# A change to a kernel

A Trainium2 kernel in raw Bass. Each change is traced through the code before it is run; then its result is given, and at the end why.

## The kernel

This version passes the check below. Parts that the changes do not touch are left out, as marked.

~~~python
import concourse.bass as bass
from concourse import mybir
from contextlib import ExitStack
def moe_block(nc, x, w_qkv, w_out, decay_param, router_w, router_b, gate_w, up_w, down_w,
              shared_gate_w, shared_up_w, shared_down_w, out):
    f32, f16, i32, u32 = mybir.dt.float32, mybir.dt.float16, mybir.dt.int32, mybir.dt.uint32
    ALU = mybir.AluOpType
    ACT = mybir.ActivationFunctionType
    AX = mybir.AxisListType
    P = 128
    NB, S, H = x.shape
    T = NB * S
    NT = T // P
    TS = S // P
    HC = H // P
    HEADS = decay_param.shape[0]
    D = H // HEADS
    E, I, _ = gate_w.shape
    K = 4
    LN_EPS = 1e-5
    DEN_EPS = 1e-6
    IC = I - P
    GU = 2 * I
    GUW = HC * 2 * GU
    DNW = 4 * H
    EW = GUW + DNW
    NE = E + 1
    PREP = 3
    EARLY = PREP * NB
    ROUTED = T * K // P + E
    TILES = ROUTED + NT
    ROUND = 4
    SCALE = 1.8
    xv = x.rearrange("b (j p) h -> b p j h", p=P)
    ctx = ExitStack()
    with ctx:
        def sb(name, shape, dt):
            return ctx.enter_context(nc.sbuf_tensor(name, shape, dt))
        def ps(name, shape, dt=f32):
            return ctx.enter_context(nc.psum_tensor(name, shape, dt))
        def sem(name):
            return ctx.enter_context(nc.semaphore(name))
        xn2_dram = nc.dram_tensor("xn2_scratch", [T, 2 * H], f16, kind="Internal").ap()
        TERMS = K + 1
        y_dram = nc.dram_tensor("y_scratch", [T * TERMS + ROUTED * P, H], f32, kind="Internal").ap()
# ... lines 46 to 50 left out
        W = sb("W", [P, NE * EW], f16)
        LATE = (NE - EARLY) * EW // 2
        late = W[:, EARLY * EW:NE * EW].bitcast(f32)
        ARENA = 8960
        arena = sb("arena", [P, ARENA], f32)[:, :]
        def carver(region, size):
            at = [0]
            def carve(words):
                a = at[0]
                at[0] += words
                assert at[0] <= size, (at[0], size)
                return region[:, a:at[0]]
            return carve
        carve = carver(late, LATE)
        xnT = carve(HC * S).rearrange("p (c t) -> p c t", c=HC)
        wqkv_sb = carve(HC * 3 * H).rearrange("p (c n) -> p c n", c=HC)
        wout_sb = carve(HC * H).rearrange("p (c n) -> p c n", c=HC)
        kv = [carve(S) for _ in range(HC)]
        kphi = [carve(S) for _ in range(HC)]
        qks = [carve(S) for _ in range(HC)]
        qphi = [carve(S) for _ in range(HC)]
        ksum = [carve(S) for _ in range(HC)]
        kvsum = [carve(S) for _ in range(HC)]
        attn_words = carve(HC * S)
        attnT = attn_words.rearrange("p (c t) -> p c t", c=HC)
        rden_rows = attn_words.rearrange("p (j h) -> p j h", j=TS)
        xn = carve(TS * H).rearrange("p (j h) -> p j h", j=TS)
        blockones_at = carve(P)
        rden = carve(TS * HEADS)
        carve = carver(arena, ARENA)
        gu_nat = carve(PREP * 3 * H).rearrange("p (e m h) -> p e m h", e=PREP, m=3)
        dn_nat = carve(PREP * HC * (I + IC)).rearrange("p (e c i) -> p e c i", e=PREP, c=HC)
        x_sb = [carve(TS * H).rearrange("p (j h) -> p j h", j=TS) for _ in range(2)]
        x1_sb = carve(TS * H).rearrange("p (j h) -> p j h", j=TS)
        xn2 = x1_sb
        xn2_split = carve(TS * H).bitcast(f16).rearrange("p (j s h) -> p j s h", j=TS, s=2)
        xT2 = [carve(H).bitcast(f16).rearrange("p (s c t) -> p s c t", s=2, c=HC) for _ in range(2)]
        STAGED = PREP * (3 * H + HC * (I + IC))
        carve = carver(arena[:, STAGED:], ARENA - STAGED)
        chosen = [carve(E * NT // 2).bitcast(f16) for _ in range(K)]
        dest = carve(E * NT)
        picked = carve(E * NT)
        wide = [carve(2 * H) for _ in range(2)]
        carve = carver(arena[:, STAGED:], K * E * NT // 2)
        lo_hot = [carve(K * P).rearrange("p (k s) -> p k s", k=K) for _ in range(2)]
        DVE_HOT = K - 1
        hi_hot = [carve(ROUTED) for _ in range(DVE_HOT)]
        last_hi_hot = [carve(ROUTED) for _ in range(2)]
        carve = carver(arena, ARENA)
# ... lines 100 to 118 left out
        idx8 = sb("idx8", [P, TS, 8], u32)
        zero = sb("zero", [P, 1], f32)
        carrier = sb("carrier", [P, 1], f32)
        eps = sb("eps", [P, TS], f32)
# ... lines 123 to 127 left out
        before = sb("before", [P, P], f16)
# ... lines 129 to 154 left out
        stats = [sb(f"stats{n}", [P, TS, 6], f32) for n in range(2)]
        mv = [sb(f"mv{n}", [P, TS, 2], f32) for n in range(2)]
        vare = [sb(f"vare{n}", [P, TS], f32) for n in range(2)]
        rstd = [sb(f"rstd{n}", [P, TS], f32) for n in range(2)]
        blockones = blockones_at
        head_sums = blockones.rearrange("p (h d) -> p h d", d=D)[:, :, 0]
# ... lines 161 to 169 left out
        psG = [psK, psQ]
        psA = [psV, psT[2]]
        psY = [psD[:, 0, 0:H], psD[:, 1, 0:H]]
        consts_loaded = sem("consts_loaded")
        wattn_loaded = sem("wattn_loaded")
        x_loaded = [sem(f"x_loaded{n}") for n in range(2)]
        residual_loaded = sem("residual_loaded")
        wstage_loaded = sem("wstage_loaded")
        x1_stored = sem("x1_stored")
        xn2_stored = sem("xn2_stored")
        setup_pool = sem("setup_pool")
        consts_made = sem("consts_made")
        setup_mm = sem("setup_mm")
        setup_act = sem("setup_act")
        setup_dve = sem("setup_dve")
        ln_stats = [sem(f"ln_stats{n}") for n in range(2)]
        ln_aggr = [sem(f"ln_aggr{n}") for n in range(2)]
        ln_vare = [sem(f"ln_vare{n}") for n in range(2)]
        ln_rstd = [sem(f"ln_rstd{n}") for n in range(2)]
        xn_ready = sem("xn_ready")
        xn_transposed = sem("xn_transposed")
        xnT_ready = sem("xnT_ready")
        k_ready, q_ready, v_ready = sem("k_ready"), sem("q_ready"), sem("v_ready")
        k_acted, q_acted = sem("k_acted"), sem("q_acted")
        kphi_done, kv_done, ksum_done = sem("kphi_done"), sem("kv_done"), sem("ksum_done")
        qphi_done, kvsum_done = sem("qphi_done"), sem("kvsum_done")
        qks_done, qkv_done = sem("qks_done"), sem("qkv_done")
        den_ready = sem("den_ready")
        den_clipped, den_inverted = sem("den_clipped"), sem("den_inverted")
        rden_spread, rden_turned = sem("rden_spread"), sem("rden_turned")
        attn_done = sem("attn_done")
        proj_ready = sem("proj_ready")
        x1_done = sem("x1_done")
        xn2_ready = sem("xn2_ready")
        hi_done = sem("hi_done")
        split_done = sem("split_done")
        xn2_transposed = sem("xn2_transposed")
# ... lines 207 to 238 left out
        R_ROUNDS, S_ROUNDS = ROUTED // ROUND, NT // ROUND
        ALL_ROUNDS = R_ROUNDS + S_ROUNDS
        def kind_of(tile, i, kind):
            if kind:
                return kind
            return None if tile < 0 or tile >= TILES else "routed" if tile < ROUTED else "shared"
        def rounds(eng, do):
            do(0, None)
            do(1, None)
            with eng.Fori(2, R_ROUNDS - 2) as i:
                do(i, "routed")
            do(R_ROUNDS - 2, None)
            do(R_ROUNDS - 1, None)
            do(R_ROUNDS, None)
            do(R_ROUNDS + 1, None)
            with eng.Fori(R_ROUNDS + 2, ALL_ROUNDS - 1) as i:
                do(i, "shared")
            do(ALL_ROUNDS - 1, None)
            do(ALL_ROUNDS, None)
        class Step:
            def __init__(self, b, parity, half, before=True, now=True, after=True):
                self.b, self.parity, self.half = b, parity, half
                self.before, self.now, self.after = before, now, after
        def steps(eng, do):
            do(Step(0, 0, 0, before=False))
            with eng.Fori(0, (NB - 2) // 2) as i:
                do(Step(2 * i + 1, 1, i))
                do(Step(2 * i + 2, 0, i + 1))
            do(Step(NB - 1, (NB - 1) % 2, (NB - 1) // 2, after=False))
            do(Step(NB, NB % 2, NB // 2, now=False, after=False))
        def wait_apart(eng, semaphore, value):
            eng.wait_ge(semaphore, value)
            nc.vector.memset(carrier[:, :], 0.0)
        SLOTS = [("prep", n) for n in range(3)] + [("xn", c) for c in range(HC)] + [("prep", n) for n in range(3, 6)] \
            + [("xn2", j) for j in range(TS)] + [("prep", n) for n in range(6, 9)]
        assert len(SLOTS) == 15
        def bank_of(kind, n):
            return psT[SLOTS.index((kind, n)) % 3]
        def evacuated(kind, n, b):
            if kind == "prep":
                return prep_lo, 9 * b + n + 1
            if kind == "xn2":
                return xT2_ready, TS * (b - 1) + n + 1
            return xnT_ready, HC * (b + 1) + n + 1
        def there(kind, st):
            return {"prep": True, "xn2": st.before, "xn": st.after}[kind]
        def wait_bank(eng, kind, n, st):
            slot = SLOTS.index((kind, n))
            for s in range(slot - 3, -1, -3):
                if there(SLOTS[s][0], st):
                    eng.wait_ge(*evacuated(*SLOTS[s], st.b))
                    return
            if st.before:
                eng.wait_ge(*evacuated(*SLOTS[slot % 3 + len(SLOTS) - 3], st.b - 1))
            elif slot % 3 < HC:
                eng.wait_ge(*evacuated("xn", slot % 3, -1))
        def load_experts(eng, which):
            routed = PREP if which is not None else E % PREP
            if which is None:
                which = bass.ds(E - routed, routed)
            for src, dst in ((gate_w[which, 0:P], gu_nat[:, 0:routed, 0]), (gate_w[which, P:I], gu_nat[0:IC, 0:routed, 1]),
                             (up_w[which, 0:P - IC], gu_nat[IC:P, 0:routed, 1]), (up_w[which, P - IC:I], gu_nat[:, 0:routed, 2])):
                eng.dma_start(dst, src.rearrange("e p h -> p e h")).then_inc(wstage_loaded, 16)
            for q in range(routed):
                eng.dma_start(dn_nat[:, q, :, 0:I], down_w[which][q:q + 1].rearrange("e (c p) i -> p (e c) i", p=P)).then_inc(wstage_loaded, 16)
            if routed < PREP:
                for src, dst in ((shared_gate_w[0:P], gu_nat[:, routed, 0]), (shared_gate_w[P:I], gu_nat[0:IC, routed, 1]),
                                 (shared_up_w[0:P - IC], gu_nat[IC:P, routed, 1]), (shared_up_w[P - IC:I], gu_nat[:, routed, 2])):
                    eng.dma_start(dst, src).then_inc(wstage_loaded, 16)
                eng.dma_start(dn_nat[:, routed, :, 0:I], shared_down_w.rearrange("(c p) i -> p c i", p=P)).then_inc(wstage_loaded, 16)
        WSTAGE = 16 * (4 + PREP)
        LATE_STEPS = range(NB + 1, -(-NE // PREP))
        LAST_WSTAGE = WSTAGE * LATE_STEPS[-1] + WSTAGE + 16 * 4
        def staged(b):
            return LAST_WSTAGE if isinstance(b, int) and b == LATE_STEPS[-1] else WSTAGE * b + WSTAGE
        WS = 256.0
        @block.sync
        def _(sp):
            def sp_round(i, kind):
                def tokens(c):
                    t = ROUND * i + c
                    if kind_of(t + ROUND, i, kind) == "shared":
                        sp.wait_ge(x_turned, t + 1)
                        sp.dma_start(xg[c], xn2_tiles[bass.ds(t + ROUND - ROUTED, 1)].rearrange("o p h -> p (o h)")).then_inc(xs_loaded[c], 16)
                def given(c):
                    t = ROUND * i + c
                    if kind_of(t, i, kind) == "shared":
                        if not first:
                            sp.wait_ge(o_done, t - ROUND - ROUTED + 1)
                        sp.dma_start(terms[c], y_v[bass.ds(t - ROUTED, 1)].rearrange("o p k h -> p (o k) h")).then_inc(terms_loaded[c], 16)
                def result(c):
                    t = ROUND * i + c
                    if kind_of(t - ROUND, i, kind) == "shared":
                        j = t - ROUND - ROUTED
                        sp.wait_ge(o_done, j + 1)
                        sp.dma_start(out_tiles[bass.ds(j, 1)].rearrange("o p h -> p (o h)"), o_sb[c]).then_inc(out_stored[c], 16)
# ... lines 335 to 347 left out
                if isinstance(i, int) and i == ALL_ROUNDS:
                    for c in range(ROUND):
                        sp.wait_ge(out_stored[c], 16 * S_ROUNDS)
            sp.dma_start(x_sb[0], xv[0]).then_inc(x_loaded[0], 16)
            sp.dma_start(wqkv_sb, w_qkv.rearrange("(c p) n -> p c n", p=P)).then_inc(wattn_loaded, 16)
            sp.dma_start(x_sb[1], xv[1]).then_inc(x_loaded[1], 16)
            load_experts(sp, bass.ds(0, PREP))
            def step(st):
# ... lines 356 to 377 left out
        def w_halves(e, part):
            off = 2 * part * GU if part < HC else GUW
            width = GU if part < HC else 2 * H
            return W[:, bass.ds(e * EW + off, width)], W[:, bass.ds(e * EW + off + width, width)], width
        @block.gpsimd
        def _(pool):
# ... lines 384 to 386 left out
            nc.gpsimd.memset(mhalf[:, :], -0.5).then_inc(consts_made, 1)
            nc.gpsimd.memset(zero[:, :], 0.0).then_inc(consts_made, 1)
            nc.gpsimd.memset(eps[:, :], LN_EPS).then_inc(consts_made, 1)
            pool.wait_ge(setup_pool, 2)
            nc.gpsimd.affine_select(out=ident32[:, :], in_=ident32[:, :], compare_op=ALU.not_equal, fill=1.0,
                                    base=0, pattern=[[-1, P]], channel_multiplier=1).then_inc(consts_made, 1)
            hv = headsel.rearrange("p (h d) -> p h d", d=D)
            nc.gpsimd.affine_select(out=hv, in_=hv, compare_op=ALU.not_equal, fill=1.0,
                                    base=0, pattern=[[-1, HEADS], [0, D]], channel_multiplier=1).then_inc(consts_made, 1)
            pool.wait_ge(consts_made, 6)
            nc.gpsimd.tensor_copy(ident16[:, :], ident32[:, :]).then_inc(consts_made, 1)
            nc.gpsimd.iota(iota_i[:, :], [[1, ROUTED]], base=0, channel_multiplier=0).then_inc(setup_pool, 1)
# ... lines 399 to 402 left out
            nc.gpsimd.iota(gtab[:, 0:K * NT], [[P, K * NT]], base=P, channel_multiplier=1).then_inc(setup_pool, 1)
            pool.wait_ge(setup_pool, 6)
            nc.gpsimd.tensor_copy(iota_e[:, :], iota_i[:, 0:E]).then_inc(route_made, 1)
            nc.gpsimd.tensor_copy(iota_s[:, :], iota_i[:, :]).then_inc(route_made, 1)
# ... lines 407 to 412 left out
            def hold(semaphore, value):
                if not isinstance(value, int):
                    value = pool.to_reg(value)
                    pool.wait_ge(route_made, 9)
                pool.wait_ge(semaphore, value)
            def pool_round(i, kind):
                for c in range(ROUND):
# ... lines 420 to 422 left out
                        gather(c)
                    if kind_of(t - ROUND, i, kind) == "routed":
                        hold(scur_done, t - ROUND + 1)
                        nc.gpsimd.indirect_dma_start(y_dram[:, :], bass.IndirectOffsetOnAxis(ap=scur[:, c:c + 1], axis=0), y_sb[c], None).then_inc(y_stored[c], 16)
                for c in range(ROUND):
                    t = ROUND * i + c
                    if kind_of(t - 1, i, kind) == "shared":
                        j, r = t - 1 - ROUTED, (c - 1) % ROUND
                        pool.wait_ge(terms_scaled, j + 1)
                        nc.gpsimd.tensor_tensor(terms[r][:, 1:3], terms[r][:, 1:3], terms[r][:, 3:5], ALU.add).then_inc(pairs_added, 1)
                        pool.wait_ge(pairs_added, j + 1)
                        nc.gpsimd.tensor_tensor(terms[r][:, 1], terms[r][:, 1], terms[r][:, 2], ALU.add).then_inc(terms_added, 1)
            def gather(c):
                nc.gpsimd.indirect_dma_start(xg[c], None, xn2_dram[:, :], bass.IndirectOffsetOnAxis(ap=gcur[:, c:c + 1], axis=0)).then_inc(xg_loaded[c], 16)
            def root(n, b):
                pool.wait_ge(ln_aggr[n], TS * b + TS)
                nc.gpsimd.tensor_tensor(vare[n][:, :], mv[n][:, :, 1], eps[:, :], ALU.add).then_inc(ln_vare[n], 1)
                pool.wait_ge(ln_vare[n], b + 1)
                nc.gpsimd.tensor_tensor(rstd[n][:, :], vare[n][:, :], mhalf[:, :], ALU.pow).then_inc(ln_rstd[n], 1)
            def double_tail(b):
                pool.wait_ge(wstage_loaded, staged(b))
                nc.gpsimd.tensor_tensor(dn_nat[:, :, :, I:I + IC], dn_nat[:, :, :, P:I],
                                        zero[:, :].unsqueeze(1).unsqueeze(1).to_broadcast([P, PREP, HC, IC]), ALU.add).then_inc(tail_doubled, 1)
            def k_sum_product(b, c):
                pool.wait_ge(qphi_done, HC * b + c + 1)
                pool.wait_ge(ksum_done, HC * b + c + 1)
                nc.gpsimd.tensor_tensor(qks[c], qphi[c], ksum[c], ALU.mult).then_inc(qks_done, 1)
            def kv_sum_product(b, c):
                pool.wait_ge(kvsum_done, HC * b + c + 1)
                nc.gpsimd.tensor_tensor(kvsum[c], qphi[c], kvsum[c], ALU.mult).then_inc(qkv_done, 1)
            def step(st):
                b = st.b
                if st.after:
                    root(0, b + 1)
                if st.now:
                    k_sum_product(b, 0)
                double_tail(b)
                if st.before:
# ... lines 461 to 463 left out
                if st.before:
                    pool.wait_ge(hi_done, b)
                    nc.gpsimd.tensor_tensor(xn2_split[:, :, 1], xn2, xn2_split[:, :, 0], ALU.subtract).then_inc(split_done, 1)
                if st.now:
                    k_sum_product(b, 1)
                    kv_sum_product(b, 1)
            root(0, 0)
            steps(pool, step)
            for b in LATE_STEPS:
                double_tail(b)
                for n in range(9):
                    m = 9 * b + n
                    hi, lo, width = w_halves(PREP * b + n // 3, n % 3)
                    pool.wait_ge(prep_hi, m + 1)
                    nc.gpsimd.tensor_tensor(lo, wide[m % 2][:, 0:width], hi, ALU.subtract).then_inc(prep_lo, 1)
            pool.wait_ge(xn2_stored, 16 * NB)
            pool.wait_ge(prep_transposed, 9 * (LATE_STEPS[-1] + 1))
            hold(gcur_done, 1)
            for c in range(ROUND):
                gather(c)
            rounds(pool, pool_round)
        @block.scalar
        def _(act):
            act.dma_start(decay_in[:, :], decay_param.rearrange("(h o) -> h o", o=1)).then_inc(consts_loaded, 16)
            act.dma_start(rb_row[:, :], router_b.rearrange("(o e) -> o e", o=1)).then_inc(consts_loaded, 16)
            act.dma_start(rw_nat, router_w).then_inc(consts_loaded, 16)
            act.dma_start(wout_sb, w_out.rearrange("(c p) n -> p c n", p=P)).then_inc(wattn_loaded, 16)
            act.wait_ge(setup_mm, 1)
            nc.scalar.activation(decay[:, :], psK[:, 0:HC], ACT.Exp, scale=-1.0).then_inc(setup_act, 1)
            nc.scalar.activation(blockones, psQ[:, 0:P], ACT.Copy).then_inc(setup_act, 1)
            nc.scalar.activation(rb[:, :], psV[:, 0:E], ACT.Copy).then_inc(setup_act, 1)
            nc.scalar.activation(rwT[:, :, 0, :], psD[:, 0, 0:HC * E].rearrange("p (c e) -> p c e", c=HC), ACT.Copy).then_inc(setup_act, 1)
            def act_round(i, kind):
                for c in range(ROUND):
                    t = ROUND * i + c
                    if kind_of(t, i, kind):
                        act.wait_ge(gu_ready, t + 1)
                        nc.scalar.activation(gate[c % 2], psG[c % 2][:, 0:I], ACT.Silu, scale=1 / WS).then_inc(silu_done, 1)
                    if kind_of(t - 1, i, kind):
                        u = (c - 1) % 2
                        act.wait_ge(a_turned, t)
                        nc.scalar.activation(aT_hi[u], psA[u][:, 0:P], ACT.Copy).then_inc(aT_hi_done, 1)
                        nc.scalar.activation(aT_tail[u][0:IC], psA[u][0:IC, P:2 * P], ACT.Copy).then_inc(aT_hi_done, 1)
                    if kind_of(t - 2, i, kind) == "routed":
                        u = c % 2
                        y = (c - 2) % ROUND
                        act.wait_ge(y_ready, t - 1)
                        if kind or t - 2 >= ROUND:
                            act.wait_ge(y_stored[y], 16 * (i if c >= 2 else i - 1))
                        nc.scalar.activation(y_sb[y], psY[u], ACT.Copy, scale=1 / WS).then_inc(y_done, 1)
                        nc.scalar.activation(scur[:, y:y + 1], stab[:, bass.ds(t - 2, 1)], ACT.Copy).then_inc(scur_done, 1)
                    if kind_of(t - 1, i, kind) == "shared":
                        j, r = t - 1 - ROUTED, (c - 1) % ROUND
                        act.wait_ge(terms_loaded[r], 16 * ((i if c >= 1 else i - 1) - R_ROUNDS + 1))
                        for k in range(1, K):
                            last = nc.scalar.activation(terms[r][:, k], terms[r][:, k], ACT.Copy, scale=share[:, bass.ds(j, 1), k])
                        last.then_inc(terms_scaled, 1)
            def xn_out(b):
                for c in range(HC):
                    act.wait_ge(xn_transposed, HC * b + c + 1)
                    nc.scalar.activation(xnT[:, c, :], bank_of("xn", c)[:, :], ACT.Copy).then_inc(xnT_ready, 1)
            def prep_out(b, n):
                act.wait_ge(prep_transposed, 9 * b + n + 1)
                dst, _, width = w_halves(PREP * b + n // 3, n % 3)
                nc.scalar.activation(dst, bank_of("prep", n)[:, 0:width], ACT.Copy, scale=WS).then_inc(prep_hi, 1)
            def k_parts(b, c):
                act.wait_ge(k_ready, HC * b + c + 1)
                nc.scalar.activation(kv[c], psK[:, :], ACT.Exp)
                nc.scalar.activation(kphi[c], psK[:, :], ACT.Relu).then_inc(k_acted, 1)
            def q_parts(b, c):
                act.wait_ge(q_ready, HC * b + c + 1)
                nc.scalar.activation(qks[c], psQ[:, :], ACT.Exp)
                nc.scalar.activation(qphi[c], psQ[:, :], ACT.Relu).then_inc(q_acted, 1)
            def step(st):
                b = st.b
                if st.before and st.after:
                    act.wait_ge(xn_ready, TS * b)
                    act.dma_start(x_sb[1 - st.parity], xv[bass.ds(b + 1, 1)].rearrange("o p j h -> p (o j) h")).then_inc(x_loaded[1 - st.parity], 16)
                if st.now:
                    k_parts(b, 0)
                if st.before:
                    act.wait_ge(den_inverted, b)
                    nc.scalar.activation(attn_words.rearrange("p (n d) -> p n d", d=D), rden[:, :].unsqueeze(2).to_broadcast([P, TS * HEADS, D]), ACT.Copy).then_inc(rden_spread, 1)
                if st.now:
                    q_parts(b, 0)
                    k_parts(b, 1)
                prep_out(b, 0)
                if st.now:
                    q_parts(b, 1)
                prep_out(b, 1)
                if st.before:
                    act.wait_ge(xn2_ready, TS * b)
                    if not st.now:
                        act.wait_ge(xn2_stored, 16 * (b - 1))
                    nc.scalar.activation(xn2_split[:, :, 0], xn2, ACT.Copy).then_inc(hi_done, 1)
                prep_out(b, 2)
                if st.after:
                    xn_out(b + 1)
                prep_out(b, 3)
                prep_out(b, 4)
                prep_out(b, 5)
                if st.before:
                    for j in range(TS):
                        act.wait_ge(xn2_transposed, TS * (b - 1) + j + 1)
                        nc.scalar.activation(xT2[j % 2].rearrange("p s c t -> p (s c t)"),
                                             bank_of("xn2", j)[:, 0:H].bitcast(f16), ACT.Copy).then_inc(xT2_ready, 1)
                for n in range(6, 9):
                    prep_out(b, n)
            xn_out(0)
            steps(act, step)
            act.wait_ge(share_shifted, 1)
            nc.scalar.activation(share[:, :, :], share[:, :, :], ACT.Exp).then_inc(share_exp, 1)
            def late_out(b, n):
                m = 9 * b + n
                hi, _, width = w_halves(PREP * b + n // 3, n % 3)
                act.wait_ge(prep_transposed, m + 1)
                if m >= 9 * LATE_STEPS[0] + 2:
                    act.wait_ge(prep_lo, m - 1)
                nc.scalar.activation(wide[m % 2][:, 0:width], psT[n % 3][:, 0:width], ACT.Copy, scale=WS)
                nc.scalar.activation(hi, psT[n % 3][:, 0:width], ACT.Copy, scale=WS).then_inc(prep_hi, 1)
            def hot(j, parity):
                k = K - 1
                if not (isinstance(j, int) and j < 2):
                    act.wait_ge(placed, K * j - K)
                nc.scalar.activation(last_hi_hot[parity], iota_s[:, :], ACT.Abs, bias=minus_hi[:, k, bass.ds(j, 1)]).then_inc(distances, 1)
                act.wait_ge(distances, j + 1)
                nc.scalar.activation(last_hi_hot[parity], last_hi_hot[parity], ACT.Relu, bias=number[:, bass.ds(K * j + k, 1)],
                                     scale=minus_number[:, bass.ds(K * j + k, 1)]).then_inc(act_hot_done, 1)
            for n in range(9):
                late_out(LATE_STEPS[0], n)
            act.wait_ge(slots_ready, 2)
            hot(0, 0)
            for n in range(9):
                hot(n + 1, (n + 1) % 2)
                late_out(LATE_STEPS[1], n)
            with act.Fori(5, NT // 2) as i:
                hot(2 * i, 0)
                hot(2 * i + 1, 1)
            rounds(act, act_round)
        @block.vector
        def _(dve):
            def norm_stats(n, src, b):
                for j in range(TS):
                    nc.vector.bn_stats(stats[n][:, j], src[:, j]).then_inc(ln_stats[n], 1)
                wait_apart(dve, ln_stats[n], TS * b + TS)
                for j in range(TS):
                    nc.vector.bn_aggr(mv[n][:, j], stats[n][:, j]).then_inc(ln_aggr[n], 1)
            dve.wait_ge(x_loaded[0], 16)
            norm_stats(0, x_sb[0], 0)
            dve.wait_ge(setup_act, 4)
            nc.vector.tensor_scalar(decay[:, :], decay[:, :], 1.0, None, ALU.add).then_inc(setup_dve, 1)
            nc.vector.tensor_tensor(rwT[:, :, 1, :], psD[:, 0, 0:HC * E].rearrange("p (c e) -> p c e", c=HC),
                                    rwT[:, :, 0, :], ALU.subtract).then_inc(setup_dve, 1)
            dve.wait_ge(setup_dve, 2)
            nc.vector.memset(logits[:, :, :], 0.0).then_inc(logits_done, 1)
            nc.vector.reciprocal(decay[:, :], decay[:, :]).then_inc(setup_dve, 1)
            dve.wait_ge(setup_dve, 3)
            def norm(n, dst, src, b, done):
                dve.wait_ge(ln_rstd[n], b + 1)
                for j in range(TS):
                    nc.vector.tensor_scalar(dst[:, j], src[:, j], mv[n][:, j, 0:1], rstd[n][:, j:j + 1],
                                            ALU.subtract, ALU.mult).then_inc(done, 1)
            def phi(b, c):
                n = HC * b + c
                dve.wait_ge(k_acted, n + 1)
                nc.vector.scalar_tensor_tensor(kphi[c], kv[c], 1.0, kphi[c], ALU.min, ALU.add).then_inc(kphi_done, 1)
                dve.wait_ge(q_acted, n + 1)
                nc.vector.scalar_tensor_tensor(qphi[c], qks[c], 1.0, qphi[c], ALU.min, ALU.add).then_inc(qphi_done, 1)
                dve.wait_ge(kphi_done, n + 1)
                nc.vector.tensor_tensor_scan(ksum[c], decay[:, c:c + 1].to_broadcast([P, S]), kphi[c], 0.0, ALU.mult, ALU.add).then_inc(ksum_done, 1)
            def k_times_v(b, c):
                dve.wait_ge(v_ready, HC * b + c + 1)
                if not (isinstance(b, int) and b == 0):
                    dve.wait_ge(attn_done, HC * b)
                nc.vector.tensor_tensor(kv[c], psV[:, :], kphi[c], ALU.mult).then_inc(kv_done, 1)
            def kv_sum(b, c):
                dve.wait_ge(kv_done, HC * b + c + 1)
                nc.vector.tensor_tensor_scan(kvsum[c], decay[:, c:c + 1].to_broadcast([P, S]), kv[c], 0.0, ALU.mult, ALU.add).then_inc(kvsum_done, 1)
            def prep_out(b, n):
                dve.wait_ge(prep_hi, 9 * b + n + 1)
                hi, dst, width = w_halves(PREP * b + n // 3, n % 3)
                nc.vector.scalar_tensor_tensor(dst, bank_of("prep", n)[:, 0:width], WS, hi, ALU.mult, ALU.subtract).then_inc(prep_lo, 1)
            def step(st):
                b = st.b
                if st.before:
# ... lines 649 to 651 left out
                    nc.vector.reciprocal(rden[:, :], rden[:, :]).then_inc(den_inverted, 1)
                if st.after:
                    dve.wait_ge(x_loaded[1 - st.parity], 16 * ((st.half if st.parity == 0 else st.half + 1) + 1))
                    norm_stats(0, x_sb[1 - st.parity], b + 1)
                if st.before:
                    for c in range(HC):
                        if c == 0:
                            dve.wait_ge(rden_turned, b)
                            dve.wait_ge(qkv_done, HC * b)
                        nc.vector.tensor_tensor(attnT[:, c, :], kvsum[c], psD[:, c, :], ALU.mult).then_inc(attn_done, 1)
                if st.now:
                    phi(b, 0)
                    k_times_v(b, 0)
                if st.before:
                    for h in range(2):
                        if h == 0:
                            dve.wait_ge(residual_loaded, 16 * b)
                        dve.wait_ge(proj_ready, 2 * (b - 1) + h + 1)
                        nc.vector.tensor_tensor(x1_sb[:, 2 * h:2 * h + 2], psD[:, h, :].rearrange("p (j h) -> p j h", h=H),
                                                x1_sb[:, 2 * h:2 * h + 2], ALU.add).then_inc(x1_done, 1)
                    dve.wait_ge(x1_done, 2 * b)
                    norm_stats(1, x1_sb, b - 1)
                if st.after:
                    dve.wait_ge(xn_transposed, HC * b + HC)
                    norm(0, xn, x_sb[1 - st.parity], b + 1, xn_ready)
                if st.now:
                    kv_sum(b, 0)
                prep_out(b, 0)
                if st.before:
                    dve.wait_ge(x1_stored, 16 * b)
                    norm(1, xn2, x1_sb, b - 1, xn2_ready)
                for n in range(1, 6):
                    prep_out(b, n)
                if st.now:
                    phi(b, 1)
                    k_times_v(b, 1)
                    kv_sum(b, 1)
                if st.before:
                    dve.wait_ge(logits_ready, TS * b)
                    nc.vector.tensor_tensor(logits[:, :, :], psD[:, 0, 0:TS * E].rearrange("p (j e) -> p j e", e=E),
                                            rb[:, :].unsqueeze(1).to_broadcast([P, TS, E]), ALU.add).then_inc(logits_done, 1)
                for n in range(6, 9):
                    prep_out(b, n)
# ... lines 695 to 705 left out
            def link(instruction):
                links[0] += 1
                instruction.then_inc(chain, 1)
                dve.wait_ge(chain, links[0])
            def dispatch():
# ... lines 711 to 715 left out
                link(v.tensor_copy(share_sum[:, :], topv[:, :, 0]))
                v.tensor_tensor(share[:, :, :], topv[:, :, :], share_sum[:, :].unsqueeze(2).to_broadcast([P, NT, K]), ALU.subtract).then_inc(share_shifted, 1)
                for k in range(K):
                    v.tensor_tensor(chosen[k].rearrange("p (e j) -> p e j", e=E), topi[:, :, k].unsqueeze(1).to_broadcast([P, E, NT]),
                                    iota_e[:, :].unsqueeze(2).to_broadcast([P, E, NT]), ALU.is_equal).then_inc(chosen_done, 1)
                dve.wait_ge(ranks_ready, 1)
                link(v.tensor_tensor_scan(dest, one[:, :].to_broadcast([P, E * NT]), psD[:, :, :].rearrange("p a b -> p (a b)"), 0.0, ALU.mult, ALU.add))
                dest_v = dest.rearrange("p (e j) -> p e j", e=E)
                v.memset(seen[:, 0:1], 0.0)
                link(v.tensor_copy(seen[:, 1:E], dest_v[:, 0:E - 1, NT - 1]))
                link(v.tensor_tensor(counts[:, :], dest_v[:, :, NT - 1], seen[:, :], ALU.subtract))
                link(v.tensor_scalar(counts_i[:, :], counts[:, :], float(P - 1), None, ALU.add))
                link(v.tensor_scalar(counts_i[:, :], counts_i[:, :], P.bit_length() - 1, None, ALU.arith_shift_right))
                link(v.tensor_copy(counts[:, :], counts_i[:, :]))
                link(v.tensor_tensor_scan(tile_end[:, :], one[:, :].to_broadcast([P, E]), counts[:, :], 0.0, ALU.mult, ALU.add))
                link(v.tensor_tensor(shift[:, :], tile_end[:, :], counts[:, :], ALU.subtract))
                link(v.scalar_tensor_tensor(shift[:, :], shift[:, :], float(P), seen[:, :], ALU.mult, ALU.subtract))
                half = E * NT // 2
                for n, bank in enumerate((psK, psQ)):
                    last = v.tensor_tensor(dest[:, n * half:(n + 1) * half], bank[:, :], dest[:, n * half:(n + 1) * half], ALU.add)
                link(last)
                link(v.tensor_tensor(dest_v, dest_v, shift[:, :].unsqueeze(2).to_broadcast([P, E, NT]), ALU.add))
                for k in range(K):
                    link(v.tensor_tensor(picked, chosen[k], dest, ALU.mult))
                    link(v.tensor_reduce(slot[:, k, :], picked.rearrange("p (e j) -> p j e", e=E), AX.X, ALU.add))
                flat = slot[:, :, :].rearrange("p k j -> p (k j)")
# ... lines 742 to 744 left out
                link(v.tensor_copy(hi, slot_i))
                link(v.scalar_tensor_tensor(lo, hi, -float(P), flat, ALU.mult, ALU.add))
                v.tensor_scalar(rest[:, 0:K * NT], hi, -1.0, None, ALU.mult).then_inc(slots_ready, 1)
                v.tensor_scalar(minus_number, number[:, :], -1.0, None, ALU.mult).then_inc(slots_ready, 1)
                for n in range(2):
                    v.tensor_scalar((counts, shift)[n][:, :], tile_end[:, :], row[:, n:n + 1], None, ALU.is_le, ALU.add, accum_out=owner[:, n:n + 1]).then_inc(owner_done, 1)
                dve.wait_ge(owner_turned, 1)
                v.memset(owner_i[:, 0:2], 0)
                v.tensor_scalar(owner_i[:, 2:], psD[0:1, 0, 0:ROUTED], float(E - 1), float(EW), ALU.min, ALU.mult).then_inc(owner_ready, 1)
                def hot(j, parity, first):
                    col = bass.ds(j, 1)
                    if not first:
                        dve.wait_ge(placed, K * j - K)
                    v.tensor_tensor(lo_hot[parity], iota_s[:, 0:P].unsqueeze(1).to_broadcast([P, K, P]),
                                    slot_lo[:, :, col].to_broadcast([P, K, P]), ALU.is_equal)
                    for k in range(DVE_HOT):
                        n = K * j + k
                        if not (first and j == 0):
                            dve.wait_ge(placed, n - K + 1)
                        v.tensor_scalar(hi_hot[k], iota_s[:, :], slot_hi[:, k, col], number[:, bass.ds(n, 1)], ALU.is_equal, ALU.mult).then_inc(hot_done, 1)
                hot(0, 0, True)
                hot(1, 1, True)
# ... lines 767 to 777 left out
                v.tensor_copy(gcur[:, :], gtab[:, 0:ROUND]).then_inc(gcur_done, 1)
                link(v.tensor_scalar(place, iota_s[:, :], float(P), row[:, 2:3], ALU.mult, ALU.add))
                v.scalar_tensor_tensor(place, table, 0.0, place, ALU.is_equal, ALU.mult)
                link(v.tensor_copy(place_i, gtab[:, :]))
                link(v.tensor_scalar(place_i, place_i, K.bit_length() - 1, None, ALU.logical_shift_left))
# ... lines 783 to 788 left out
                link(v.reciprocal(share_sum[:, :], share_sum[:, :]))
                v.scalar_tensor_tensor(share[:, :, :], share[:, :, :], SCALE, share_sum[:, :].unsqueeze(2).to_broadcast([P, NT, K]), ALU.mult, ALU.mult).then_inc(share_done, 1)
                dve.wait_ge(share_done, 1)
            def turn_out(tile, c, kind):
                dve.wait_ge(x_turned, tile + 1)
                nc.vector.tensor_copy(xT[c % 2].rearrange("p s c t -> p (s c t)"), psX[c % 2]).then_inc(xT_done, 1)
                if kind_of(tile + ROUND, None, kind) == "routed":
                    nc.vector.tensor_copy(gcur[:, c % ROUND:c % ROUND + 1], gtab[:, bass.ds(tile + ROUND, 1)]).then_inc(gcur_done, 1)
            def dve_round(i, kind):
                if isinstance(i, int) and i == 0:
                    turn_out(0, 0, None)
                for c in range(ROUND):
# ... lines 801 to 803 left out
                    if kind_of(t - 2, i, kind) == "shared":
                        j, r = t - 2 - ROUTED, (c - 2) % ROUND
                        dve.wait_ge(terms_added, j + 1)
                        nc.vector.scalar_tensor_tensor(terms[r][:, 0], terms[r][:, 0], share[:, bass.ds(j, 1), 0], terms[r][:, 1], ALU.mult, ALU.add).then_inc(o_started, 1)
                    if kind_of(t, i, kind):
                        dve.wait_ge(silu_done, t + 1)
                        nc.vector.scalar_tensor_tensor(act32[c % 2], psG[c % 2][:, I:GU], 1 / WS, gate[c % 2], ALU.mult, ALU.mult).then_inc(a_done, 1)
                    if kind_of(t - 1, i, kind):
                        u = (c - 1) % 2
                        dve.wait_ge(aT_hi_done, 2 * t)
                        nc.vector.tensor_tensor(aT_lo[u], psA[u][:, 0:P], aT_hi[u], ALU.subtract)
                        nc.vector.tensor_tensor(aT_tail[u][IC:P], psA[u][0:IC, P:2 * P], aT_tail[u][0:IC], ALU.subtract).then_inc(aT_lo_done, 1)
                    if kind_of(t - 2, i, kind) == "shared":
                        j, r = t - 2 - ROUTED, (c - 2) % ROUND
                        if kind or j >= ROUND:
                            dve.wait_ge(out_stored[r], 16 * ((i if c >= 2 else i - 1) - R_ROUNDS))
                        dve.wait_ge(o_started, j + 1)
                        dve.wait_ge(y_ready, t - 1)
                        nc.vector.scalar_tensor_tensor(o_sb[r], psY[c % 2], 1 / WS, terms[r][:, 0], ALU.mult, ALU.add).then_inc(o_done, 1)
            norm(0, xn, x_sb[0], 0, xn_ready)
            steps(dve, step)
            dispatch()
            rounds(dve, dve_round)
        @block.tensor
        def _(pe):
            pe.wait_ge(consts_made, 7)
            pe.wait_ge(consts_loaded, 48)
            for c in range(HC):
                nc.tensor.matmul(psK[:, c:c + 1], headsel[:, c * P:(c + 1) * P], decay_in[:, :], start=True, stop=True)
            nc.tensor.matmul(psQ[:, 0:P], headsel[:, 0:P], headsel[:, 0:P], start=True, stop=True)
            nc.tensor.matmul(psV[:, 0:E], ones_row, rb_row[:, :], start=True, stop=True)
            for c in range(HC):
                last = nc.tensor.transpose(psD[:, 0, c * E:(c + 1) * E], rw_nat[:, c * P:(c + 1) * P], ident32[0:E, 0:E])
            last.then_inc(setup_mm, 1)
            def xn_in(b):
                pe.wait_ge(xn_ready, TS * b + TS)
                for c in range(HC):
                    for j in range(TS):
                        last = nc.tensor.transpose(bank_of("xn", c)[:, j * P:(j + 1) * P], xn[:, j, c * P:(c + 1) * P], ident32[:, :])
                    last.then_inc(xn_transposed, 1)
            def prep_in(st, n, late=False):
                if n == 0:
                    pe.wait_ge(wstage_loaded, staged(st.b))
                if n == 2:
                    pe.wait_ge(tail_doubled, st.b + 1)
                if not late:
                    wait_bank(pe, "prep", n, st)
                elif not (st.b == LATE_STEPS[0] and n < 3):
                    pe.wait_ge(prep_hi, 9 * st.b + n - 2)
                bank, q, part = psT[n % 3] if late else bank_of("prep", n), n // 3, n % 3
# ... lines 854 to 862 left out
            def late_and_dispatch():
# ... lines 864 to 878 left out
                last.then_inc(owner_turned, 1)
                def hot(j, parity, first=False, last=False):
                    for k in range(K):
                        if k < DVE_HOT:
                            pe.wait_ge(hot_done, DVE_HOT * j + k + 1)
                        else:
                            pe.wait_ge(act_hot_done, j + 1)
                        nc.tensor.matmul(psV[:, 0:ROUTED], lo_hot[parity][:, k], hi_hot[k] if k < DVE_HOT else last_hi_hot[parity], start=(first and k == 0), stop=(last and k == K - 1)).then_inc(placed, 1)
                hot(0, 0, first=True)
                assert len(LATE_STEPS) == 2
# ... lines 889 to 899 left out
            def turn_in(tile, c, i, kind):
                if kind == "routed":
                    pe.wait_ge(xg_loaded[c % ROUND], 16 * (i + 1 + c // ROUND))
                else:
                    pe.wait_ge(xs_loaded[c % ROUND], 16 * (i + 1 + c // ROUND - R_ROUNDS))
                for n in range(2 * HC):
                    last = nc.tensor.transpose(psX[c % 2][:, n * P:(n + 1) * P], xg[c % ROUND][:, n * P:(n + 1) * P], ident16[:, :])
                last.then_inc(x_turned, 1)
            expert_at = [pe.alloc_register(f"expert_at{n}") for n in range(ROUND + 2)]
            def experts_of(i):
                pe.load(expert_at, owner_i[0:1, bass.ds(ROUND * i, ROUND + 2)])
                return [pe.snap(r, min_val=0, max_val=(E - 1) * EW) for r in expert_at]
# ... lines 912 to 946 left out
            def project(dst, st, c, which, acted, ready):
                n = HC * st.b + c
                if not (isinstance(n, int) and n == 0):
                    pe.wait_ge(acted, n)
                for h in range(HC):
                    last = nc.tensor.matmul(dst[:, :], wqkv_sb[:, h, which * H + c * P:which * H + (c + 1) * P], xnT[:, h, :],
                                            start=(h == 0), stop=(h == HC - 1))
                last.then_inc(ready, 1)
            def step(st):
# ... lines 956 to 988 left out
                if st.after:
                    for c in range(HC):
                        wait_bank(pe, "xn", c, st)
                    xn_in(b + 1)
                for n in range(3, 6):
# ... lines 994 to 1009 left out
            def route(b, j):
                pe.wait_ge(xT2_ready, TS * (b - 1) + j + 1)
                if j == 0:
                    pe.wait_ge(x1_done, 2 * b)
                n = 0
                for sx, sw in ((0, 0), (0, 1), (1, 0)):
                    for c in range(HC):
                        last = nc.tensor.matmul(psD[:, 0, j * E:(j + 1) * E], xT2[j % 2][:, sx, c, :], rwT[:, c, sw, :],
                                                start=(n == 0), stop=(n == 3 * HC - 1))
                        n += 1
                last.then_inc(logits_ready, 1)
            def den(b):
                pe.wait_ge(qks_done, HC * b)
                pe.wait_ge(logits_done, b)
                for c in range(HC):
                    for j in range(TS):
                        n = j * HEADS + c * P // D
                        last = nc.tensor.matmul(psD[:, 0, n:n + P // D], qks[c][:, j * P:(j + 1) * P], head_sums, start=True, stop=True)
                last.then_inc(den_ready, 1)
# ... lines 1029 to 1034 left out
_INS = ['L0_attn_x', 'L0_attn_w_qkv', 'L0_attn_w_out', 'L0_attn_decay_param', 'L0_ffn_router_w', 'L0_ffn_router_b',
        'L0_ffn_gate_w', 'L0_ffn_up_w', 'L0_ffn_down_w', 'L0_ffn_shared_gate_w', 'L0_ffn_shared_up_w', 'L0_ffn_shared_down_w']
_OUTS = [((8, 512, 256), 'float32')]
def kernel(**inputs):
# ... lines 1039 to 1044 left out
    for name in _INS:
        a = _np.ascontiguousarray(inputs[name])
        arrays[f"in_{name}_dram"] = a
        args.append(nc.dram_tensor(f"in_{name}_dram", a.shape, _mybir.dt.from_np(a.dtype), kind="ExternalInput").ap())
    for i, (shape, dtype) in enumerate(_OUTS):
        dt = _mybir.dt.from_np(_np.dtype(dtype))
        args.append(nc.dram_tensor(f"out_{i}_dram", shape, dt, kind="ExternalOutput").ap())
# ... lines 1052 to 1056 left out
~~~

## The check

Each version is built for the chip and then run in the instruction-level simulator with its race detector on. The run must end, and the outputs must be finite and agree with the reference within bounds. A version can fail by a data race, a semaphore race, a deadlock, NaN or inf, wrong values, a read of memory that it has not written, or a refusal by the build. The simulator fills memory that was never written with NaN and refuses most reads of bytes that still belong to an earlier tile. The race detector takes semaphore waits and drains, with what follows from them, as order. Queue order serves between TensorE's matmuls and transposes, except in the row-tile case below; on another engine it does not order a compute instruction's write after an earlier compute instruction's read, whatever the distance. It also counts as data races, when nothing orders them, two engines on one PSUM bank and 32-partition quadrant, reads included; two matmuls from different row tiles of one tiling mode into one bank and quadrant; and two Pool instructions in which different Q7 cores both read or both write the same 16 partitions, the cores being counted from each operand's start partition. A wait on an engine's compute instruction covers its earlier compute instructions. Most reads of SBUF or PSUM bytes last written under another tensor's name are refused, padding included.

## Change 1, to the kernel above

~~~diff
--- before.py
+++ after.py
@@ -76,6 +76,7 @@
         rden_rows = attn_words.rearrange("p (j h) -> p j h", j=TS)
         xn = carve(TS * H).rearrange("p (j h) -> p j h", j=TS)
         blockones_at = carve(P)
+        ln_shift = carve(TS)
         rden = carve(TS * HEADS)
         carve = carver(arena, ARENA)
         gu_nat = carve(PREP * 3 * H).rearrange("p (e m h) -> p e m h", e=PREP, m=3)
@@ -185,6 +186,7 @@
         ln_stats = [sem(f"ln_stats{n}") for n in range(2)]
         ln_aggr = [sem(f"ln_aggr{n}") for n in range(2)]
         ln_vare = [sem(f"ln_vare{n}") for n in range(2)]
+        shift_made, shift_ready = sem("shift_made"), sem("shift_ready")
         ln_rstd = [sem(f"ln_rstd{n}") for n in range(2)]
         xn_ready = sem("xn_ready")
         xn_transposed = sem("xn_transposed")
@@ -439,6 +441,11 @@
                 nc.gpsimd.tensor_tensor(vare[n][:, :], mv[n][:, :, 1], eps[:, :], ALU.add).then_inc(ln_vare[n], 1)
                 pool.wait_ge(ln_vare[n], b + 1)
                 nc.gpsimd.tensor_tensor(rstd[n][:, :], vare[n][:, :], mhalf[:, :], ALU.pow).then_inc(ln_rstd[n], 1)
+                if n == 0:
+                    pool.wait_ge(ln_rstd[n], b + 1)
+                    nc.gpsimd.tensor_tensor(ln_shift, mv[n][:, :, 0], rstd[n][:, :], ALU.mult).then_inc(shift_made, 1)
+                    pool.wait_ge(shift_made, b + 1)
+                    nc.gpsimd.tensor_tensor(ln_shift, zero[:, :].to_broadcast([P, TS]), ln_shift, ALU.subtract).then_inc(shift_ready, 1)
             def double_tail(b):
                 pool.wait_ge(wstage_loaded, staged(b))
                 nc.gpsimd.tensor_tensor(dn_nat[:, :, :, I:I + IC], dn_nat[:, :, :, P:I],
@@ -526,6 +533,10 @@
                 act.wait_ge(prep_transposed, 9 * b + n + 1)
                 dst, _, width = w_halves(PREP * b + n // 3, n % 3)
                 nc.scalar.activation(dst, bank_of("prep", n)[:, 0:width], ACT.Copy, scale=WS).then_inc(prep_hi, 1)
+            def first_norm(b, src):
+                act.wait_ge(shift_ready, b + 1)
+                for j in range(TS):
+                    nc.scalar.activation(xn[:, j], src[:, j], ACT.Identity, scale=rstd[0][:, j:j + 1], bias=ln_shift[:, j:j + 1]).then_inc(xn_ready, 1)
             def k_parts(b, c):
                 act.wait_ge(k_ready, HC * b + c + 1)
                 nc.scalar.activation(kv[c], psK[:, :], ACT.Exp)
@@ -547,6 +558,9 @@
                 if st.now:
                     q_parts(b, 0)
                     k_parts(b, 1)
+                if st.after:
+                    act.wait_ge(xn_transposed, HC * b + HC)
+                    first_norm(b + 1, x_sb[1 - st.parity])
                 prep_out(b, 0)
                 if st.now:
                     q_parts(b, 1)
@@ -569,6 +583,7 @@
                                              bank_of("xn2", j)[:, 0:H].bitcast(f16), ACT.Copy).then_inc(xT2_ready, 1)
                 for n in range(6, 9):
                     prep_out(b, n)
+            first_norm(0, x_sb[0])
             xn_out(0)
             steps(act, step)
             act.wait_ge(share_shifted, 1)
@@ -605,6 +620,8 @@
             def norm_stats(n, src, b):
                 for j in range(TS):
                     nc.vector.bn_stats(stats[n][:, j], src[:, j]).then_inc(ln_stats[n], 1)
+                if n == 0 and not (isinstance(b, int) and b == 0):
+                    dve.wait_ge(shift_ready, b)
                 wait_apart(dve, ln_stats[n], TS * b + TS)
                 for j in range(TS):
                     nc.vector.bn_aggr(mv[n][:, j], stats[n][:, j]).then_inc(ln_aggr[n], 1)
@@ -671,9 +688,6 @@
                                                 x1_sb[:, 2 * h:2 * h + 2], ALU.add).then_inc(x1_done, 1)
                     dve.wait_ge(x1_done, 2 * b)
                     norm_stats(1, x1_sb, b - 1)
-                if st.after:
-                    dve.wait_ge(xn_transposed, HC * b + HC)
-                    norm(0, xn, x_sb[1 - st.parity], b + 1, xn_ready)
                 if st.now:
                     kv_sum(b, 0)
                 prep_out(b, 0)
@@ -820,7 +834,6 @@
                         dve.wait_ge(o_started, j + 1)
                         dve.wait_ge(y_ready, t - 1)
                         nc.vector.scalar_tensor_tensor(o_sb[r], psY[c % 2], 1 / WS, terms[r][:, 0], ALU.mult, ALU.add).then_inc(o_done, 1)
-            norm(0, xn, x_sb[0], 0, xn_ready)
             steps(dve, step)
             dispatch()
             rounds(dve, dve_round)
~~~

### Trace

1. The diff, hunk by hunk.
 - `ln_shift = carve(TS)` takes 4 words in the `late` part of `W`, before `rden`, which moves by 4 words.
 - `shift_made, shift_ready`: two new semaphores.
 - `root` on Pool, for `n == 0`: two more instructions, reading `mv[0]`, `rstd[0]` and `zero` and writing `ln_shift`.
 - `first_norm` on ScalarE: reads `x_sb`, `rstd[0]` and `ln_shift`, writes `xn`, increments `xn_ready`.
 - ScalarE `step`: under `st.after`, waits on `xn_transposed`, then calls `first_norm(b + 1, ...)` before `prep_out(b, 0)`.
 - ScalarE start: `first_norm(0, x_sb[0])` before `xn_out(0)`.
 - `norm_stats` on VectorE: `wait_ge(shift_ready, b)` for `n == 0`, except at the integer b = 0.
 - VectorE `step`: the `norm(0, ...)` block and its `xn_transposed` wait go.
 - VectorE start: `norm(0, xn, x_sb[0], 0, xn_ready)` goes, and with it a wait on `ln_rstd[0]` ≥ 1.

2. Space for `ln_shift`. Output shape (8, 512, 256) gives NB = 8, S = 512, H = 256, TS = 4, HC = 2, EARLY = 24. The tail split `aT_tail[u][IC:P]` filled from `0:IC` implies IC = 64, so I = 192 and EW = 1536 + 1024 = 2560. Two late steps with `LATE_STEPS = range(9, ...)` put NE between 31 and 33. With NE = 33, LATE is 9 × 2560 / 2 = 11520 words. The carves through `blockones_at` total 1024 + 1536 + 512 + 6 × 1024 + 1024 + 1024 + 128 = 11392, leaving 128 words for `4 + 4 * HEADS`. HEADS is not printed as a number; eight heads would need 36 words. No printed value makes the assert fail, so no refusal follows here.

3. Are those bytes reused? Word 11392 is f16 column 22784 of the late region, in expert 32's down-projection low half, written in the last late step. Pool writes it after `prep_hi` from ScalarE's `late_out`, which follows every `first_norm` in ScalarE's queue. The tensor name is `W` throughout. This closes.

4. Operand legality. The Pool instructions use SBUF only, over partitions 0–127, so each Q7 core keeps its own 16 partitions. `zero` is written on Pool before `pool.wait_ge(consts_made, 6)`. The in-place subtract follows `pool.wait_ge(shift_made, b + 1)`, and the multiply follows `pool.wait_ge(ln_rstd[n], b + 1)`. The Trainium skill's ScalarE page gives `func(scale * in + bias)` with [128,1] pointer operands, so scale `rstd` and bias `-mean * rstd` give (x − mean) · rstd. The arithmetic is right.

5. Is `mv[0]` overwritten while Pool still reads the mean? At b = 1, VectorE waits `shift_ready` ≥ 1 before `bn_aggr`, after Pool's multiply for batch 0. For a middle batch b = 4 it waits ≥ 4, which is root 3. For the last, b = 7, it waits ≥ 7. The new wait closes this one.

6. Does removing the VectorE norm expose `stats[0]`? `bn_stats` for b = 1 stands before the new wait and overwrites what `bn_aggr` for b = 0 read. Between them VectorE executes `dve.wait_ge(setup_dve, 3)`, whose increments come from later VectorE instructions and so cover the earlier `bn_aggr`. In later steps waits such as `x1_done` separate the pair. Closed.

7. `xn` reuse: `first_norm(b + 1)` waits `xn_transposed` ≥ HC·b + HC. At b = 0 that is 2, both increments of `xn_in(0)`. Closed. `x_sb` reuse: the step 1 reload of `x_sb[0]` follows `act.wait_ge(xn_ready, TS * b)`, 4 at b = 1, so all of `first_norm(0)` is done. Closed.

8. Deadlock: `first_norm(1)` in ScalarE's step 0 needs `shift_ready` = 2, from Pool's `root(0, 1)`, the first work of Pool's step 0. That needs `ln_aggr[0]` = 8 from VectorE's `norm_stats(0, x_sb[1], 1)`, first in VectorE's step 0, needing `x_loaded[1]` = 16 and `shift_ready` = 1. Neither needs a later ScalarE instruction. In later steps VectorE first needs the denominator of the previous batch, whose Pool products belong to the previous step. No cycle appears in the printed lines; the TensorE step is partly left out.

9. What keeps Pool from overwriting `rstd[0]` and `ln_shift` while ScalarE still reads them? Pool's `root` waits only on `ln_aggr[0]` and on its own semaphores. For a middle case, `root(0, 4)` in step 3 overwrites what `first_norm(3)` read in ScalarE's step 2. There `first_norm(3)` precedes `prep_out(2, 0)` on ScalarE, whose `prep_hi` VectorE awaits in its own step 2, before the `bn_aggr` of step 3. The path ScalarE → `prep_hi` → VectorE → `ln_aggr` → Pool orders it. The same path serves `root(0, 7)`, and `root(0, 2)` through `prep_out(0, 0)`.

10. The first trip: `root(0, 1)` against `first_norm(0)`. Pool runs `root(0, 0)` and then `steps(pool, step)`, whose first action in step 0 is `root(0, 1)`. It waits `ln_aggr[0]` ≥ 8, writes `vare[0]`, waits `ln_vare[0]` ≥ 2, then writes `rstd[0]`; next it writes `ln_shift`. Meanwhile ScalarE, released by `shift_ready` = 1, reads `rstd[0][:, j:j + 1]` and `ln_shift[:, j:j + 1]` in four activations of 256 elements.

11. Does VectorE carry an order from `first_norm(0)` to `ln_aggr[0]` = 8? Its waits up to there are `x_loaded[0]`, its own `ln_stats[0]`, `setup_act` ≥ 4, `setup_dve`, `x_loaded[1]` ≥ 16 and `shift_ready` ≥ 1. The four `setup_act` increments precede `first_norm(0)` on ScalarE. `x_loaded[1]` comes from a transfer that the sync engine starts at the outset. `shift_ready` is raised by Pool before ScalarE starts reading. The partly omitted denominator block lies under `st.before`, false in step 0. None awaits `xn_ready` or another later ScalarE increment.

12. Formerly the reader was VectorE's own `norm(0, ...)`, ahead of `bn_aggr` for b = 1 in that queue, so Pool's `ln_aggr[0]` wait covered it. With the reader on ScalarE that cover is gone for this trip. The Trainium skill's overview page states that engines run in parallel and are ordered only by semaphores, so the write after read is unordered.

13. Weighing: the uncovered pair is ScalarE's read of `rstd[0]` (and `ln_shift`) for batch 0 against Pool's write for batch 1. The missing order is in the code on every schedule, whatever values result. Later batches are covered by `prep_hi`; the other suspicions closed. The forecast is a data race at the first step.

Verdict before the run: it fails with a data race (chance of passing: 4 in 100).

### Result

The version failed with a data race.

~~~text
RaceCondition: Single-core race (core 0)
WRITE(rstd0) without proper synchronization with prior op READ(rstd0) which is Activation instruction #9, but this WRITE is only synchronized with Activation instructions through #8.
Prior Instruction I-955 : ACT Activation wait:S[shift_ready]>=1 out=[dt.float32@W_set+40960:[[42240, 128], [1, 256]]] in=[dt.float32@arena_set+3840:[[8960, 128], [1, 256]], dt.float32@W_set+42112:[[42240, 128], [1, 1]], dt.float32@rstd0_set:[[4, 128], [1, 1]], 0] func=ActivationFunctionType.Identity  update:S[xn_ready]++1
Current Instruction I-484 :  PL TensorTensor wait:S[ln_vare0]>=2 out=[dt.float32@rstd0_set:[[4, 128], [1, 4]]] in=[dt.float32@vare0_set:[[4, 128], [1, 4]], dt.float32@mhalf_set:[[4, 128], [1, 4]]] op=AluOpType.pow  update:S[ln_rstd0]++1
~~~

## Trying a fix

Steps 10 to 12 found this fault: the READ(rstd0) by Activation #9, I-955, is `first_norm(0)`, and I-484 with `ln_vare0` >= 2 is `root(0, 1)`. Before overwriting `rstd[0]` and `ln_shift`, `root(0, b)` needs `xn_ready` ≥ `TS * b`.

~~~diff
--- before.py
+++ after.py
@@ -438,4 +438,6 @@
                 nc.gpsimd.indirect_dma_start(xg[c], None, xn2_dram[:, :], bass.IndirectOffsetOnAxis(ap=gcur[:, c:c + 1], axis=0)).then_inc(xg_loaded[c], 16)
             def root(n, b):
+                if n == 0 and not (isinstance(b, int) and b == 0):
+                    pool.wait_ge(xn_ready, TS * b)
                 pool.wait_ge(ln_aggr[n], TS * b + TS)
                 nc.gpsimd.tensor_tensor(vare[n][:, :], mv[n][:, :, 1], eps[:, :], ALU.add).then_inc(ln_vare[n], 1)
~~~

All four `first_norm` reads of batch b - 1 now precede Pool's writes of `rstd[0]` and `ln_shift`. The count fits: ScalarE raises `xn_ready` by `TS` per batch. In step b the wait needs `first_norm(b)`, which stands in ScalarE's step b - 1, or at the start for b = 0, and depends on Pool's earlier root, so no cycle shows. The left-out TensorE step could still hide a lost order or a deadlock; a pass is likely. Chance of passing: 85 in 100.

The patched version passed the check.

The run confirms that the missing order was the fault, in the simulator; the patched version was not run on a chip. The wait cures it, since Pool now waits for ScalarE's reads. It stands before the add that writes `vare[0]`, so it also holds back an add that ScalarE's reads do not touch. A wait just before the `ALU.pow` instruction would leave that overlap. For later batches it repeats the order that step 9 found.

## Why change 1 failed

Before the change, `norm(0, xn, x_sb[0], 0, xn_ready)` read `rstd[0]` on VectorE ahead of batch 1's `bn_aggr`, so `ln_aggr` covered the reader.

A chip is exposed too: `root(0, 1)` could replace `rstd[0]` or `ln_shift` before all four activations read them, giving wrong normalized rows; not run.

The trace in hindsight. Steps 10 to 12 decided it. Recounted: the message's row of 42240 words gives NE = 33 at EW = 2560, inside the "between 31 and 33" of step 2. `ln_shift` at word 42112 is 11392 past 30720, as step 2 added. Expert 32's low half in step 3 also holds. Step 2 left HEADS open; the run built, which settles the space doubt. Step 8 rested partly on the left-out TensorE step; the patched version's pass settles the deadlock doubt for the simulator only.

To carry over. When a read of a reused buffer moves to another engine, trace the writer's next-pass wait back to the new reader, separately for the first pass, where the chain that covers later passes may not exist yet.
